# A change to a kernel

A Trainium2 kernel in raw Bass. Each change is traced through the code before it is run; then its result is given, and at the end why.

## The reference

~~~python
import numpy as np
import jax
import jax.numpy as jnp
def _softmax(x, axis=-1):
    return jax.nn.softmax(x, axis=axis)
def _gelu(x):
    return jax.nn.gelu(x, approximate=True)
def _silu(x):
    return jax.nn.silu(x)
def _sigmoid(x):
    return jax.nn.sigmoid(x)
def _layernorm(x, axis=-1, eps=1e-05):
    m = jnp.mean(x, axis=axis, keepdims=True)
    v = jnp.var(x, axis=axis, keepdims=True)
    return (x - m) / jnp.sqrt(v + eps)
def _scatter_add(tgt, idx, src, axis=0):
    return tgt.at[idx].add(src)
def _segment_sum(src, seg, n):
    return jax.ops.segment_sum(src, seg, n)
kernel_name = 'mk_adj_preln_d1_adj_r2_b4b1c4'
def setup_inputs(seed: int=0):
    np.random.seed(seed)
    _w = jnp.asarray
    def _rec_inputs():
        import jax
        import jax.numpy as jnp
        _gk = jax.random.key(seed)
        x = 7.22e-05 + 1 * jax.random.normal(jax.random.fold_in(_gk, 1), (8, 2048, 128), jnp.float32)
        _a = jax.random.bernoulli(jax.random.fold_in(_gk, 2), 0.00390625, (2048, 2048))
        _a = jnp.logical_or(_a, jnp.swapaxes(_a, -1, -2))
        _a = jnp.logical_or(_a, jnp.eye(2048, dtype=bool))
        _af = _a.astype(jnp.float32)
        _af = _af * jax.random.uniform(jax.random.fold_in(_gk, 3), (2048, 2048), jnp.float32, 0.05, 0.119748)
        adj = _af
        return (x, adj)
    x, adj = _rec_inputs()
    def _L0_gnn_setup():
        import jax, jax.numpy as jnp
        import numpy as np
        B, N, F_IN, F_OUT = (8, 2048, 128, 128)
        key = jax.random.key(seed)
        k1, k2, k3 = jax.random.split(key, 3)
        H = jax.random.normal(k1, (B, N, F_IN), dtype=jnp.float32)
        W = jax.random.normal(k2, (F_IN, F_OUT), dtype=jnp.float32) * (1.0 / np.sqrt(F_IN))
        A = jax.random.normal(k3, (N, N), dtype=jnp.float32) * (1.414 * np.sqrt(2.0 / (N + N)))
        return {'H': H, 'W': W, 'A': A}
    _L0_gnn_all = _L0_gnn_setup()
    _L0_gnn_in = {k: v for k, v in _L0_gnn_all.items() if k in ('W',)}
    del _L0_gnn_all
    return {'x': x, 'adj': adj, 'L0_gnn_W': _L0_gnn_in['W']}
def reference(x, adj, L0_gnn_W):
    import jax
    import jax.numpy as jnp
    def _L0_gnn_ref(H, W, A):
        import jax, jax.numpy as jnp
        import numpy as np
        B, N, F_IN, F_OUT = (8, 2048, 128, 128)
        HW = jnp.einsum('bnf,fo->bno', H, W)
        A_norm = jax.nn.relu((A + A.T) * 0.5)
        D = jnp.sum(A_norm, axis=1)
        D_safe = jnp.where(D > 0, D, 1.0)
        d_inv_sqrt = jnp.where(D > 0, D_safe ** (-0.5), 0.0)
        DAD = d_inv_sqrt[:, None] * A_norm * d_inv_sqrt[None, :]
        L_norm = jnp.eye(N, dtype=H.dtype) - DAD
        out = jnp.einsum('nm,bmo->bno', L_norm, HW)
        return jax.nn.relu(out)
    h = jnp.maximum(_layernorm(x, axis=-1), 0.0)
    x = x + _L0_gnn_ref(h, L0_gnn_W, adj)
    return x
_drawn_inputs = setup_inputs
def setup_inputs(seed=0):
    import zlib
    import numpy as np
    out = dict(_drawn_inputs(seed))
    spreads = {}
    factors = {}
    for name, (base, spread) in spreads.items():
        noise = np.random.default_rng([zlib.crc32(name.encode()), seed]).standard_normal(out[name].shape)
        drawn = base * np.exp(spread * noise) if base else spread * noise
        out[name] = jnp.asarray(drawn.astype(out[name].dtype))
    for name, factor in factors.items():
        out[name] = (out[name] * factor).astype(out[name].dtype)
    return out
~~~

## The kernel

This version passes the check below.

~~~python
from contextlib import ExitStack
import concourse.bass as bass
from concourse import mybir
ALU = mybir.AluOpType
ACT = mybir.ActivationFunctionType
F32 = mybir.dt.float32
F16 = mybir.dt.float16
P = 128
LN_EPS = 1e-5
LO_UP = 2048.0
G_UP = 512.0
def gnn_kernel(nc: bass.Bass, x: bass.AP, adj: bass.AP, W: bass.AP, out: bass.AP):
    B, N, F = x.shape
    NB = N // P
    CW = 512
    BPC = CW // P
    NCH = N // CW
    ROWS, COLS, XLN, DIAG = 3, 2, 5, 3
    HALF = NB // 2
    assert F == P and B % 2 == 0 and NB % BPC == 0
    row_at, col_at, at = [], [], 0
    for s in range(ROWS):
        row_at.append(at)
        at += (NB - s) * P
    for s in range(COLS):
        col_at.append(at)
        at += (NB - 1 - s) * P
    STAGE = at
    def blocks_of(first):
        return [(j, min(BPC, NB - j)) for j in range(first, NB, BPC)]
    t_before = [sum(len(blocks_of(s)) for s in range(k)) for k in range(NB + 1)]
    f_before = [sum(len(blocks_of(s + 1)) for s in range(k)) for k in range(NB + 1)]
    with ExitStack() as ctx:
        def sb(name, shape, dt):
            return ctx.enter_context(nc.sbuf_tensor(name, shape, dt))
        def psum(name, shape, dt):
            return ctx.enter_context(nc.psum_tensor(name, shape, dt))
        def sem(name):
            return ctx.enter_context(nc.semaphore(name))
        mat = sb("mat", [P, NB, 2, N], F16)
        stage = sb("stage", [P, STAGE], F32)
        xln = sb("xln", [P, XLN, 2, F], F32)
        g = sb("g", [P, 2, NB, 3, F], F16)
        diag = sb("diag", [P, DIAG, P], F32)
        norm2 = sb("norm2", [P, 2, F], F32)
        w_sb = sb("w_sb", [F, F], F32)
        ident = sb("ident", [P, P], F32)
        ident16 = sb("ident16", [P, P], F16)
        ones_hi = sb("ones_hi", [P, 1], F16)
        ones_lo = sb("ones_lo", [P, 1], F16)
        minus_half = sb("minus_half", [P, NB], F32)
        rowacc = sb("rowacc", [P, NB], F32)
        deg = sb("deg", [P, NB], F32)
        stats2 = sb("stats2", [P, NB, 2, 6], F32)
        mv2 = sb("mv2", [P, NB, 2, 2], F32)
        pre3 = sb("pre3", [P, NB, 3], F32)
        inv3 = sb("inv3", [P, NB, 3], F32)
        gain2 = sb("gain2", [P, NB, 2], F32)
        y_in = sb("y_in", [P, NB], F32)
        y_out = sb("y_out", [P, NB], F32)
        stats = sb("stats", [P, NB, 6], F32)
        mv = sb("mv", [P, NB, 2], F32)
        veps = sb("veps", [P, NB], F32)
        rstd = sb("rstd", [P, NB], F32)
        gain = sb("gain", [P, NB], F32)
        xs = stage[:, 0:2 * NB * F].rearrange("p (b t f) -> p b t f", b=2, t=NB)
        at = 2 * NB * F
        norm = stage[:, at:at + NB * F].rearrange("p (t f) -> p t f", t=NB)
        at += NB * F
        u_sb = stage[:, at:at + 2 * CW].rearrange("p (s n) -> p s n", s=2)
        at += 2 * CW
        o_sb = stage[:, at:at + 2 * CW].rearrange("p (s t f) -> p s t f", s=2, f=F)
        acc = psum("acc", [P, NCH, CW], F32)
        tp = psum("tp", [P, 2, CW], F32)
        ft = psum("ft", [P, BPC, 2, P], F16)
        dps = psum("dps", [P, CW], F32)
        ident_zero = sem("ident_zero")
        ident_done = sem("ident_done")
        ident16_done = sem("ident16_done")
        consts_done = sem("consts_done")
        w_here = sem("w_here")
        row_here = [sem(f"row_here{s}") for s in range(ROWS)]
        col_here = [sem(f"col_here{s}") for s in range(COLS)]
        xln_here = [sem(f"xln_here{s}") for s in range(XLN)]
        piece_here = [sem(f"piece_here{i}") for i in range(NCH)]
        adjT_ready = sem("adjT_ready")
        sum_done = sem("sum_done")
        relu_done = sem("relu_done")
        hi_done = sem("hi_done")
        lo_done = sem("lo_done")
        colsum_done = sem("colsum_done")
        deg_done = sem("deg_done")
        stats2_done = sem("stats2_done")
        mv2_done = sem("mv2_done")
        pre3_done = sem("pre3_done")
        inv3_done = sem("inv3_done")
        gain2_done = sem("gain2_done")
        norm2_done = sem("norm2_done")
        ghi2_done = sem("ghi2_done")
        glo2_done = sem("glo2_done")
        gneg2_done = sem("gneg2_done")
        diag_copied = sem("diag_copied")
        diag_done = sem("diag_done")
        diag_hi_done = sem("diag_hi_done")
        shell_done = sem("shell_done")
        matT_ready = sem("matT_ready")
        matT_stored = sem("matT_stored")
        y_done = sem("y_done")
        x_here = [sem(f"x_here{s}") for s in range(2)]
        acc_ready = sem("acc_ready")
        u_ready = sem("u_ready")
        uw_ready = sem("uw_ready")
        relu_out_done = sem("relu_out_done")
        add_done = sem("add_done")
        stored = [sem(f"stored{s}") for s in range(2)]
        stats_done = sem("stats_done")
        mv_done = sem("mv_done")
        veps_done = sem("veps_done")
        rstd_done = sem("rstd_done")
        gain_done = sem("gain_done")
        norm_done = sem("norm_done")
        ghi_done = sem("ghi_done")
        glo_done = sem("glo_done")
        gneg_done = sem("gneg_done")
        x_blocks = x.rearrange("b (t p) f -> b p t f", p=P)
        out_blocks = out.rearrange("b (t p) f -> b p t f", p=P)
        def row_part(k, j, n):
            o = row_at[k % ROWS] + (j - k) * P
            return stage[:, o:o + n * P]
        def col_part(k, j):
            o = col_at[k % COLS] + (j - k - 1) * P
            return stage[:, o:o + P]
        def row_loads(k):
            return k // ROWS + (k % ROWS != 0)
        def col_loads(k):
            return k // COLS + (k % COLS != 0)
        block = ctx.enter_context(nc.Block())
        @block.sync
        def _(sp):
            def load_shell(k):
                if k >= ROWS:
                    sp.wait_ge(lo_done, k - ROWS + 1)
                    sp.wait_ge(diag_copied, k - ROWS + 1)
                sp.dma_start(row_part(k, k, NB - k), adj[k * P:(k + 1) * P, k * P:N]).then_inc(row_here[k % ROWS], 16)
                if k + 1 < NB:
                    if k >= COLS:
                        sp.wait_ge(adjT_ready, t_before[k - COLS + 1])
                    dst = stage[:, col_at[k % COLS]:col_at[k % COLS] + (NB - 1 - k) * P]
                    sp.dma_start(dst.rearrange("p (j c) -> p j c", c=P),
                                 adj[(k + 1) * P:N, k * P:(k + 1) * P].rearrange("(j p) c -> p j c", p=P)
                                 ).then_inc(col_here[k % COLS], 16)
                load_xln(k)
            def load_xln(k):
                if k >= XLN:
                    sp.wait_ge(norm2_done, 2 * (k - XLN + 1))
                sp.dma_start(xln[:, k % XLN], x[0:2, k * P:(k + 1) * P, :].rearrange("b p f -> p b f")
                             ).then_inc(xln_here[k % XLN], 16)
            for i, (j, n) in enumerate(blocks_of(0)):
                sp.dma_start(row_part(0, j, n), adj[0:P, j * P:(j + n) * P]).then_inc(piece_here[i], 16)
                jc, nc_ = (1, n - 1) if j == 0 else (j, n)
                dst = stage[:, col_at[0] + (jc - 1) * P:col_at[0] + (jc - 1 + nc_) * P]
                sp.dma_start(dst.rearrange("p (j c) -> p j c", c=P),
                             adj[jc * P:(jc + nc_) * P, 0:P].rearrange("(j p) c -> p j c", p=P)
                             ).then_inc(piece_here[i], 16)
                if i == 0:
                    load_xln(0)
            for k in range(1, NB):
                load_shell(k)
                if k == 1:
                    sp.dma_start(w_sb[:, :], W).then_inc(w_here, 16)
            def load_x(b, par):
                for h in range(2):
                    ts = slice(h * HALF, (h + 1) * HALF)
                    sp.dma_start(xs[:, par, ts, :], x_blocks[b, :, ts, :]).then_inc(x_here[par], 16)
            sp.wait_ge(shell_done, NB)
            load_x(0, 0)
            load_x(1, 1)
            def store(b, j, par):
                sp.wait_ge(add_done, NCH * b + j + 1)
                sp.dma_start(out_blocks[b, :, j * BPC:(j + 1) * BPC, :], o_sb[:, par]).then_inc(stored[par], 16)
            for j in range(NCH):
                store(0, j, j % 2)
            with sp.Fori(0, B // 2 - 1) as i:
                for b, par in ((2 * i + 1, 1), (2 * i + 2, 0)):
                    sp.wait_ge(add_done, NCH * b)
                    load_x(b + 1, 1 - par)
                    for j in range(NCH):
                        store(b, j, j % 2)
            for j in range(NCH):
                store(B - 1, j, j % 2)
            for s in range(2):
                sp.wait_ge(stored[s], 16 * B * NCH // 2)
        @block.gpsimd
        def _(pool):
            nc.gpsimd.memset(ident[:, :], 0.0).then_inc(ident_zero, 1)
            pool.wait_ge(ident_zero, 1)
            nc.gpsimd.affine_select(out=ident[:, :], in_=ident[:, :], compare_op=ALU.not_equal, fill=1.0,
                                    base=0, pattern=[[-1, P]], channel_multiplier=1).then_inc(ident_done, 1)
            nc.gpsimd.memset(ones_hi[:, :], -LO_UP).then_inc(consts_done, 1)
            nc.gpsimd.memset(ones_lo[:, :], 1.0).then_inc(consts_done, 1)
            nc.gpsimd.memset(minus_half[:, :], -0.5).then_inc(consts_done, 1)
            pool.wait_ge(consts_done, 3)
            def copy_diag(k):
                pool.wait_ge(relu_done, k + 1)
                if k >= DIAG:
                    pool.wait_ge(shell_done, k - DIAG + 1)
                nc.gpsimd.tensor_scalar(diag[:, k % DIAG, :], row_part(k, k, 1), 1.0, 1.0, ALU.mult, ALU.mult
                                        ).then_inc(diag_copied, 1)
            def hi_half(k):
                if k + 1 < NB:
                    pool.wait_ge(relu_done, k + 1)
                    nc.gpsimd.tensor_scalar(mat[:, k, 0, (k + 1) * P:N], row_part(k, k + 1, NB - 1 - k),
                                            -1.0 / LO_UP, 1.0, ALU.mult, ALU.mult).then_inc(hi_done, 1)
            copy_diag(0)
            for k in range(NB):
                pool.wait_ge(mv2_done, k + 1)
                nc.gpsimd.tensor_scalar(pre3[:, k, 0:2], mv2[:, k, :, 1], LN_EPS, None, ALU.add
                                        ).then_inc(pre3_done, 1)
                pool.wait_ge(deg_done, k + 1)
                nc.gpsimd.tensor_scalar(pre3[:, k, 2:3], deg[:, k:k + 1], 0.0, deg[:, k:k + 1], ALU.is_le, ALU.add
                                        ).then_inc(pre3_done, 1)
                pool.wait_ge(pre3_done, 2 * k + 2)
                nc.gpsimd.tensor_tensor(inv3[:, k, :], pre3[:, k, :], minus_half[:, 0:3], ALU.pow
                                        ).then_inc(inv3_done, 1)
                pool.wait_ge(inv3_done, k + 1)
                nc.gpsimd.tensor_scalar(gain2[:, k, :], inv3[:, k, 0:2], inv3[:, k, 2:3], G_UP, ALU.mult, ALU.mult
                                        ).then_inc(gain2_done, 1)
                if k == 0:
                    hi_half(0)
                if k + 1 < NB:
                    hi_half(k + 1)
                pool.wait_ge(ghi2_done, k + 1)
                nc.gpsimd.tensor_scalar(g[:, :, k, 2, :], g[:, :, k, 0, :], -1.0 / LO_UP, 1.0, ALU.mult, ALU.mult
                                        ).then_inc(gneg2_done, 1)
                if k + 1 < NB:
                    copy_diag(k + 1)
            nc.gpsimd.tensor_scalar(y_in[:, :], inv3[:, :, 2], G_UP, 1.0, ALU.mult, ALU.mult).then_inc(y_done, 1)
            nc.gpsimd.tensor_scalar(y_out[:, :], inv3[:, :, 2], LO_UP / G_UP, 1.0, ALU.mult, ALU.mult
                                    ).then_inc(y_done, 1)
            pool.wait_ge(y_done, 2)
            def add_x(b, j, par):
                pool.wait_ge(relu_out_done, NCH * b + j + 1)
                o = o_sb[:, j % 2]
                nc.gpsimd.tensor_tensor(o, o, xs[:, par, j * BPC:(j + 1) * BPC, :], ALU.add).then_inc(add_done, 1)
            def gains(b):
                pool.wait_ge(mv_done, b - 1)
                nc.gpsimd.nop(nofuse=True)
                nc.gpsimd.tensor_scalar(veps[:, :], mv[:, :, 1], LN_EPS, None, ALU.add).then_inc(veps_done, 1)
                pool.wait_ge(veps_done, b - 1)
                nc.gpsimd.tensor_tensor(rstd[:, :], veps[:, :], minus_half[:, :], ALU.pow).then_inc(rstd_done, 1)
                pool.wait_ge(rstd_done, b - 1)
                nc.gpsimd.tensor_tensor(gain[:, :], rstd[:, :], y_in[:, :], ALU.mult).then_inc(gain_done, 1)
            def g_neg(b, h, par):
                pool.wait_ge(glo_done, 2 * (b - 2) + h + 1)
                nc.gpsimd.nop(nofuse=True)
                t = slice(h * HALF, (h + 1) * HALF)
                nc.gpsimd.tensor_scalar(g[:, par, t, 2, :], g[:, par, t, 0, :], -1.0 / LO_UP, 1.0,
                                        ALU.mult, ALU.mult).then_inc(gneg_done, 1)
            pool.wait_ge(x_here[0], 32)
            for j in range(NCH - 1):
                add_x(0, j, 0)
            with pool.Fori(0, B // 2 - 1) as i:
                for b, par in ((2 * i + 1, 1), (2 * i + 2, 0)):
                    add_x(b - 1, NCH - 1, 1 - par)
                    gains(b + 1)
                    pool.wait_ge(x_here[par], 32 * (i + 2 - par))
                    add_x(b, 0, par)
                    g_neg(b + 1, 0, 1 - par)
                    add_x(b, 1, par)
                    g_neg(b + 1, 1, 1 - par)
                    add_x(b, 2, par)
            add_x(B - 2, NCH - 1, 0)
            for j in range(NCH):
                add_x(B - 1, j, 1)
        @block.vector
        def _(dve):
            def sums(k, first=0, last=NCH):
                for i, (j, n) in list(enumerate(blocks_of(k)))[first:last]:
                    c = t_before[k] + i
                    if k == 0:
                        dve.wait_ge(piece_here[i], 32)
                    elif i == 0:
                        dve.wait_ge(row_here[k % ROWS], 16 * row_loads(k))
                    dve.wait_ge(adjT_ready, c + 1)
                    nc.vector.tensor_tensor(row_part(k, j, n), row_part(k, j, n), tp[:, c % 2, 0:n * P], ALU.add
                                            ).then_inc(sum_done, 1)
            def statistics2(k):
                dve.wait_ge(xln_here[k % XLN], 16 * (k // XLN + 1))
                for b in range(2):
                    nc.vector.bn_stats(stats2[:, k, b, :], xln[:, k % XLN, b, :]).then_inc(stats2_done, 1)
                dve.wait_ge(stats2_done, 2 * k + 2)
                nc.vector.bn_aggr(mv2[:, k, 0, :], stats2[:, k, 0, :])
                nc.vector.bn_aggr(mv2[:, k, 1, :], stats2[:, k, 1, :]).then_inc(mv2_done, 1)
            def lo_half(k):
                if k + 1 < NB:
                    dve.wait_ge(hi_done, k + 1)
                    nc.vector.scalar_tensor_tensor(
                        out=mat[:, k, 1, (k + 1) * P:N], in0=mat[:, k, 0, (k + 1) * P:N], scalar=LO_UP,
                        in1=row_part(k, k + 1, NB - 1 - k), op0=ALU.mult, op1=ALU.add).then_inc(lo_done, 1)
            def finish_norm(k):
                d = diag[:, k % DIAG, :]
                dve.wait_ge(gain2_done, k + 1)
                for b in range(2):
                    nc.vector.tensor_scalar(norm2[:, b, :], xln[:, k % XLN, b, :], mv2[:, k, b, 0:1],
                                            gain2[:, k, b:b + 1], ALU.subtract, ALU.mult).then_inc(norm2_done, 1)
                dve.wait_ge(diag_copied, k + 1)
                nc.vector.scalar_tensor_tensor(out=d, in0=ident[:, :], scalar=pre3[:, k, 2:3], in1=d,
                                               op0=ALU.mult, op1=ALU.subtract).then_inc(diag_done, 1)
            def finish_lo(k):
                d = diag[:, k % DIAG, :]
                dve.wait_ge(ghi2_done, k + 1)
                nc.vector.scalar_tensor_tensor(out=g[:, :, k, 1, :], in0=norm2[:, :, :], scalar=0.0,
                                               in1=g[:, :, k, 0, :], op0=ALU.max, op1=ALU.subtract
                                               ).then_inc(glo2_done, 1)
                dve.wait_ge(diag_hi_done, k + 1)
                nc.vector.scalar_tensor_tensor(
                    out=mat[:, k, 1, k * P:(k + 1) * P], in0=mat[:, k, 0, k * P:(k + 1) * P], scalar=LO_UP,
                    in1=d, op0=ALU.mult, op1=ALU.subtract).then_inc(shell_done, 1)
            dve.wait_ge(ident_done, 1)
            nc.vector.tensor_copy(ident16[:, :], ident[:, :]).then_inc(ident16_done, 1)
            statistics2(0)
            sums(0)
            sums(1, 0, 2)
            finish_norm(0)
            sums(1, 2)
            lo_half(0)
            finish_lo(0)
            sums(2)
            lo_half(1)
            for k in range(NB - 1):
                statistics2(k + 1)
                if k + 3 < NB:
                    sums(k + 3, 0, 2)
                finish_norm(k + 1)
                if k + 3 < NB:
                    sums(k + 3, 2)
                finish_lo(k + 1)
                if k + 2 < NB:
                    lo_half(k + 2)
            def layernorm(b, b_index, par):
                dve.wait_ge(x_here[par], 32 * (b_index + 1))
                for t in range(NB):
                    i = nc.vector.bn_stats(stats[:, t, :], xs[:, par, t, :])
                i.then_inc(stats_done, 1)
                dve.wait_ge(stats_done, b - 1)
                nc.vector.nop(nofuse=True)
                for t in range(NB):
                    i = nc.vector.bn_aggr(mv[:, t, :], stats[:, t, :])
                i.then_inc(mv_done, 1)
                dve.wait_ge(gain_done, b - 1)
                for h in range(2):
                    for t in range(HALF):
                        tt = h * HALF + t
                        i = nc.vector.tensor_scalar(norm[:, tt, :], xs[:, par, tt, :], mv[:, tt, 0:1],
                                                    gain[:, tt:tt + 1], ALU.subtract, ALU.mult)
                    i.then_inc(norm_done, 1)
                    dve.wait_ge(ghi_done, 2 * (b - 2) + h + 1)
                    ts = slice(h * HALF, (h + 1) * HALF)
                    nc.vector.scalar_tensor_tensor(out=g[:, par, ts, 1, :], in0=norm[:, ts, :], scalar=0.0,
                                                   in1=g[:, par, ts, 0, :], op0=ALU.max, op1=ALU.subtract
                                                   ).then_inc(glo_done, 1)
            with dve.Fori(0, B // 2 - 1) as i:
                layernorm(2 * i + 2, i + 1, 0)
                layernorm(2 * i + 3, i + 1, 1)
        @block.scalar
        def _(act):
            def relu(k):
                act.wait_ge(sum_done, t_before[k + 1])
                r = row_part(k, k, NB - k)
                nc.scalar.activation(r, r, ACT.Relu, scale=0.5 * LO_UP, accum_out=rowacc[:, k:k + 1]
                                     ).then_inc(relu_done, 1)
            def mirror(k, i):
                if i < len(blocks_of(k + 1)):
                    j, n = blocks_of(k + 1)[i]
                    act.wait_ge(matT_ready, f_before[k] + i + 1)
                    nc.scalar.activation(mat[:, j:j + n, :, k * P:(k + 1) * P], ft[:, 0:n], ACT.Copy
                                         ).then_inc(matT_stored, 1)
            def degree(k):
                act.wait_ge(relu_done, k + 1)
                if k == 0:
                    nc.scalar.activation(deg[:, 0:1], rowacc[:, 0:1], ACT.Copy).then_inc(deg_done, 1)
                else:
                    act.wait_ge(colsum_done, k)
                    nc.scalar.activation(deg[:, k:k + 1], dps[:, k:k + 1], ACT.Identity, bias=rowacc[:, k:k + 1]
                                         ).then_inc(deg_done, 1)
            def finish(k):
                act.wait_ge(norm2_done, 2 * k + 2)
                nc.scalar.activation(g[:, :, k, 0, :], norm2[:, :, :], ACT.Relu).then_inc(ghi2_done, 1)
                act.wait_ge(diag_done, k + 1)
                nc.scalar.activation(mat[:, k, 0, k * P:(k + 1) * P], diag[:, k % DIAG, :], ACT.Copy,
                                     scale=1.0 / LO_UP).then_inc(diag_hi_done, 1)
            relu(0)
            degree(0)
            finish(0)
            relu(1)
            for k in range(NB):
                if k + 1 < NB:
                    degree(k + 1)
                if k + 2 < NB:
                    relu(k + 2)
                mirror(k, 0)
                mirror(k, 1)
                if k + 1 < NB:
                    finish(k + 1)
                mirror(k, 2)
                mirror(k, 3)
            def u_copy(c, j):
                act.wait_ge(acc_ready, c + 1)
                nc.scalar.activation(u_sb[:, j % 2], acc[:, j, :], ACT.Copy).then_inc(u_ready, 1)
            def relu_out(c, j, first_users):
                act.wait_ge(uw_ready, c + 1)
                if first_users is not None:
                    act.wait_ge(stored[j % 2], 16 * first_users)
                for t in range(BPC):
                    i = nc.scalar.activation(o_sb[:, j % 2, t, :], tp[:, j % 2, t * P:(t + 1) * P], ACT.Relu,
                                             scale=y_out[:, j * BPC + t:j * BPC + t + 1])
                i.then_inc(relu_out_done, 1)
            act.wait_ge(y_done, 2)
            u_copy(0, 0)
            u_copy(1, 1)
            for j in range(2, NCH):
                act.wait_ge(uw_ready, j - 1)
                u_copy(j, j)
                relu_out(j - 2, j - 2, None)
            relu_out(NCH - 2, NCH - 2, 1)
            def g_hi(b, h, par):
                act.wait_ge(norm_done, 2 * (b - 2) + h + 1)
                ts = slice(h * HALF, (h + 1) * HALF)
                if h == 0:
                    act.wait_ge(acc_ready, NCH * (b - 1))
                nc.scalar.activation(g[:, par, ts, 0, :], norm[:, ts, :], ACT.Relu).then_inc(ghi_done, 1)
            def batch(b, par, ln):
                for j in range(NCH):
                    if ln and j >= NCH - 2:
                        g_hi(b + 1, j - (NCH - 2), 1 - par)
                    c = NCH * b + j
                    act.wait_ge(uw_ready, c - 1)
                    u_copy(c, j)
                    relu_out(c - 1, (j - 1) % NCH, 2 * b + (j - 1) // 2)
            with act.Fori(0, B // 2 - 1) as i:
                batch(2 * i + 1, 1, True)
                batch(2 * i + 2, 0, True)
            batch(B - 1, 1, False)
            relu_out(NCH * B - 1, NCH - 1, (NCH * B - 1) // 2)
        @block.tensor
        def _(pe):
            def adj_transposes(k, i, j, n):
                c = t_before[k] + i
                if k == 0:
                    pe.wait_ge(piece_here[i], 32)
                elif i == 0:
                    pe.wait_ge(row_here[k % ROWS], 16 * row_loads(k))
                    if k + 1 < NB:
                        pe.wait_ge(col_here[k % COLS], 16 * col_loads(k))
                if c >= 2:
                    pe.wait_ge(sum_done, c - 1)
                for b in range(n):
                    src = row_part(k, k, 1) if j + b == k else col_part(k, j + b)
                    t = nc.tensor.transpose(tp[:, c % 2, b * P:(b + 1) * P], src, ident[:, :])
                t.then_inc(adjT_ready, 1)
            def mat_transposes(k, i, j, n):
                c = f_before[k] + i
                if c >= 1:
                    pe.wait_ge(matT_stored, c)
                for b in range(n):
                    for h in range(2):
                        t = nc.tensor.transpose(ft[:, b, h, :], mat[:, k, h, (j + b) * P:(j + b + 1) * P],
                                                ident16[:, :])
                t.then_inc(matT_ready, 1)
            def column_sums(k):
                pe.wait_ge(lo_done, k + 1)
                if k >= 1:
                    pe.wait_ge(deg_done, k + 1)
                for j in range(k + 1, NB):
                    for h, ones in ((0, ones_hi), (1, ones_lo)):
                        m = nc.tensor.matmul(dps[:, j:j + 1], mat[:, k, h, j * P:(j + 1) * P], ones[:, :],
                                             start=(k == 0 and j == 1 and h == 0), stop=False,
                                             skip_group_check=True)
                m.then_inc(colsum_done, 1)
            def products(m, j, par):
                cols = slice(j * CW, (j + 1) * CW)
                nc.tensor.matmul(acc[:, j, :], g[:, par, m, 0, :], mat[:, m, 0, cols], start=(m == 0), stop=False)
                nc.tensor.matmul(acc[:, j, :], g[:, par, m, 1, :], mat[:, m, 0, cols], start=False, stop=False)
                return nc.tensor.matmul(acc[:, j, :], g[:, par, m, 2, :], mat[:, m, 1, cols],
                                        start=False, stop=(m == NB - 1))
            def times_w(c, j, ordinary):
                pe.wait_ge(u_ready, c + 1)
                if ordinary:
                    pe.wait_ge(relu_out_done, c - 1)
                for t in range(BPC):
                    i = nc.tensor.matmul(tp[:, j % 2, t * P:(t + 1) * P], u_sb[:, j % 2, t * P:(t + 1) * P],
                                         w_sb[:, :], start=True, stop=True)
                i.then_inc(uw_ready, 1)
            pe.wait_ge(ident_done, 1)
            pe.wait_ge(ident16_done, 1)
            pe.wait_ge(consts_done, 2)
            for k in range(3):
                for i, (j, n) in enumerate(blocks_of(k)):
                    adj_transposes(k, i, j, n)
                if k == 1:
                    column_sums(0)
            for k in range(NB):
                if k >= 1:
                    pe.wait_ge(matT_stored, f_before[k])
                pe.wait_ge(glo2_done, k + 1)
                pe.wait_ge(gneg2_done, k + 1)
                pe.wait_ge(shell_done, k + 1)
                ahead = blocks_of(k + 3) if k + 3 < NB else []
                mirror = blocks_of(k + 1)
                for j in range(NCH):
                    last = products(k, j, 0)
                    if k == NB - 1:
                        last.then_inc(acc_ready, 1)
                        if j == 1:
                            pe.wait_ge(w_here, 16)
                        if j >= 1:
                            times_w(j - 1, j - 1, j - 1 >= 2)
                    if j < len(ahead):
                        adj_transposes(k + 3, j, *ahead[j])
                    if j < len(mirror):
                        mat_transposes(k, j, *mirror[j])
                if k + 2 < NB:
                    column_sums(k + 1)
            def batch(b, par, waits_for_g=True):
                for j in range(NCH):
                    c = NCH * b + j
                    pe.wait_ge(u_ready, c - NCH + 1)
                    for m in range(NB):
                        if waits_for_g and j == 0 and m % HALF == 0:
                            pe.wait_ge(glo_done, 2 * (b - 2) + m // HALF + 1)
                            pe.wait_ge(gneg_done, 2 * (b - 2) + m // HALF + 1)
                        last = products(m, j, par)
                    last.then_inc(acc_ready, 1)
                    times_w(c - 1, (j - 1) % NCH, True)
            batch(1, 1, waits_for_g=False)
            with pe.Fori(1, B // 2) as i:
                batch(2 * i, 0)
                batch(2 * i + 1, 1)
            times_w(NCH * B - 1, NCH - 1, True)
_INS = ['x', 'adj', 'L0_gnn_W']
_OUTS = [((8, 2048, 128), 'float32')]
def kernel(**inputs):
    import numpy as _np
    import concourse.bacc as _bacc
    from concourse import mybir as _mybir
    from concourse.bass_utils import run_bass_kernel_spmd as _run
    nc = _bacc.Bacc("TRN2", target_bir_lowering=False, num_devices=1)
    arrays, args = {}, []
    for name in _INS:
        a = _np.ascontiguousarray(inputs[name])
        arrays[f"in_{name}_dram"] = a
        args.append(nc.dram_tensor(f"in_{name}_dram", a.shape, _mybir.dt.from_np(a.dtype), kind="ExternalInput").ap())
    for i, (shape, dtype) in enumerate(_OUTS):
        dt = _mybir.dt.from_np(_np.dtype(dtype))
        args.append(nc.dram_tensor(f"out_{i}_dram", shape, dt, kind="ExternalOutput").ap())
    gnn_kernel(nc, *args)
    r = _run(nc, [arrays], core_ids=[0])
    got = tuple(r.results[0][f"out_{i}_dram"] for i in range(len(_OUTS)))
    return got[0]
~~~

## The check

Each version is built for the chip and then run in the instruction-level simulator with its race detector on. The run must end, and the outputs must be finite and agree with the reference within bounds. A version can fail by a data race, a semaphore race, a deadlock, NaN or inf, wrong values, a read of memory that it has not written, or a refusal by the build. The simulator fills memory that was never written with NaN and refuses most reads of bytes that still belong to an earlier tile. The race detector takes semaphore waits and drains, with what follows from them, as order. Queue order serves between TensorE's matmuls and transposes, except in the row-tile case below; on another engine it does not order a compute instruction's write after an earlier compute instruction's read, whatever the distance. It also counts as data races, when nothing orders them, two engines on one PSUM bank and 32-partition quadrant, reads included; two matmuls from different row tiles of one tiling mode into one bank and quadrant; and two Pool instructions in which different Q7 cores both read or both write the same 16 partitions, the cores being counted from each operand's start partition. A wait on an engine's compute instruction covers its earlier compute instructions. Most reads of SBUF or PSUM bytes last written under another tensor's name are refused, padding included.

## Change 1, to the kernel above

~~~diff
--- before.py
+++ after.py
@@ -15,7 +15,7 @@
     CW = 512
     BPC = CW // P
     NCH = N // CW
-    ROWS, COLS, XLN, DIAG = 3, 2, 5, 3
+    ROWS, COLS, XLN, DIAG = 4, 2, 5, 3
     HALF = NB // 2
     assert F == P and B % 2 == 0 and NB % BPC == 0
     row_at, col_at, at = [], [], 0
@@ -49,6 +49,7 @@
         ones_hi = sb("ones_hi", [P, 1], F16)
         ones_lo = sb("ones_lo", [P, 1], F16)
         minus_half = sb("minus_half", [P, NB], F32)
+        colacc = sb("colacc", [P, NB], F32)
         rowacc = sb("rowacc", [P, NB], F32)
         deg = sb("deg", [P, NB], F32)
         stats2 = sb("stats2", [P, NB, 2, 6], F32)
@@ -72,8 +73,7 @@
         o_sb = stage[:, at:at + 2 * CW].rearrange("p (s t f) -> p s t f", s=2, f=F)
         acc = psum("acc", [P, NCH, CW], F32)
         tp = psum("tp", [P, 2, CW], F32)
-        ft = psum("ft", [P, BPC, 2, P], F16)
-        dps = psum("dps", [P, CW], F32)
+        ft = psum("ft", [P, 2, BPC, 2, P], F16)
         ident_zero = sem("ident_zero")
         ident_done = sem("ident_done")
         ident16_done = sem("ident16_done")
@@ -88,7 +88,8 @@
         relu_done = sem("relu_done")
         hi_done = sem("hi_done")
         lo_done = sem("lo_done")
-        colsum_done = sem("colsum_done")
+        colsum_ready = sem("colsum_ready")
+        colacc_done = sem("colacc_done")
         deg_done = sem("deg_done")
         stats2_done = sem("stats2_done")
         mv2_done = sem("mv2_done")
@@ -134,6 +135,24 @@
             return k // ROWS + (k % ROWS != 0)
         def col_loads(k):
             return k // COLS + (k % COLS != 0)
+        uses = []
+        for k in range(2):
+            uses += [("T", k, i) for i in range(len(blocks_of(k)))]
+        uses.append(("C", 0, 0))
+        uses += [("T", 2, i) for i in range(len(blocks_of(2)))]
+        for k in range(NB):
+            if k + 3 < NB:
+                uses += [("T", k + 3, i) for i in range(len(blocks_of(k + 3)))]
+            if k + 2 < NB:
+                uses.append(("C", k + 1, 0))
+        use_of = {u: n for n, u in enumerate(uses)}
+        def tp_free(pe, n):
+            if n >= 2:
+                kind, k, i = uses[n - 2]
+                if kind == "T":
+                    pe.wait_ge(sum_done, t_before[k] + i + 1)
+                else:
+                    pe.wait_ge(colacc_done, k + 1)
         block = ctx.enter_context(nc.Block())
         @block.sync
         def _(sp):
@@ -199,7 +218,8 @@
             nc.gpsimd.memset(ones_hi[:, :], -LO_UP).then_inc(consts_done, 1)
             nc.gpsimd.memset(ones_lo[:, :], 1.0).then_inc(consts_done, 1)
             nc.gpsimd.memset(minus_half[:, :], -0.5).then_inc(consts_done, 1)
-            pool.wait_ge(consts_done, 3)
+            nc.gpsimd.memset(colacc[:, :], 0.0).then_inc(consts_done, 1)
+            pool.wait_ge(consts_done, 4)
             def copy_diag(k):
                 pool.wait_ge(relu_done, k + 1)
                 if k >= DIAG:
@@ -216,6 +236,11 @@
                 pool.wait_ge(mv2_done, k + 1)
                 nc.gpsimd.tensor_scalar(pre3[:, k, 0:2], mv2[:, k, :, 1], LN_EPS, None, ALU.add
                                         ).then_inc(pre3_done, 1)
+                pool.wait_ge(relu_done, k + 1)
+                if k >= 1:
+                    pool.wait_ge(colacc_done, k)
+                nc.gpsimd.tensor_tensor(deg[:, k:k + 1], rowacc[:, k:k + 1], colacc[:, k:k + 1], ALU.add
+                                        ).then_inc(deg_done, 1)
                 pool.wait_ge(deg_done, k + 1)
                 nc.gpsimd.tensor_scalar(pre3[:, k, 2:3], deg[:, k:k + 1], 0.0, deg[:, k:k + 1], ALU.is_le, ALU.add
                                         ).then_inc(pre3_done, 1)
@@ -282,8 +307,15 @@
                     elif i == 0:
                         dve.wait_ge(row_here[k % ROWS], 16 * row_loads(k))
                     dve.wait_ge(adjT_ready, c + 1)
-                    nc.vector.tensor_tensor(row_part(k, j, n), row_part(k, j, n), tp[:, c % 2, 0:n * P], ALU.add
+                    bank = use_of["T", k, i] % 2
+                    nc.vector.tensor_tensor(row_part(k, j, n), row_part(k, j, n), tp[:, bank, 0:n * P], ALU.add
                                             ).then_inc(sum_done, 1)
+            def add_colsums(k):
+                if k == 0:
+                    dve.wait_ge(consts_done, 4)
+                dve.wait_ge(colsum_ready, k + 1)
+                c = colacc[:, k + 1:NB]
+                nc.vector.tensor_tensor(c, c, tp[:, use_of["C", k, 0] % 2, k + 1:NB], ALU.add).then_inc(colacc_done, 1)
             def statistics2(k):
                 dve.wait_ge(xln_here[k % XLN], 16 * (k // XLN + 1))
                 for b in range(2):
@@ -325,9 +357,12 @@
             sums(1, 2)
             lo_half(0)
             finish_lo(0)
+            add_colsums(0)
             sums(2)
             lo_half(1)
             for k in range(NB - 1):
+                if k >= 1:
+                    add_colsums(k)
                 statistics2(k + 1)
                 if k + 3 < NB:
                     sums(k + 3, 0, 2)
@@ -372,17 +407,10 @@
             def mirror(k, i):
                 if i < len(blocks_of(k + 1)):
                     j, n = blocks_of(k + 1)[i]
-                    act.wait_ge(matT_ready, f_before[k] + i + 1)
-                    nc.scalar.activation(mat[:, j:j + n, :, k * P:(k + 1) * P], ft[:, 0:n], ACT.Copy
+                    c = f_before[k] + i
+                    act.wait_ge(matT_ready, c + 1)
+                    nc.scalar.activation(mat[:, j:j + n, :, k * P:(k + 1) * P], ft[:, c % 2, 0:n], ACT.Copy
                                          ).then_inc(matT_stored, 1)
-            def degree(k):
-                act.wait_ge(relu_done, k + 1)
-                if k == 0:
-                    nc.scalar.activation(deg[:, 0:1], rowacc[:, 0:1], ACT.Copy).then_inc(deg_done, 1)
-                else:
-                    act.wait_ge(colsum_done, k)
-                    nc.scalar.activation(deg[:, k:k + 1], dps[:, k:k + 1], ACT.Identity, bias=rowacc[:, k:k + 1]
-                                         ).then_inc(deg_done, 1)
             def finish(k):
                 act.wait_ge(norm2_done, 2 * k + 2)
                 nc.scalar.activation(g[:, :, k, 0, :], norm2[:, :, :], ACT.Relu).then_inc(ghi2_done, 1)
@@ -390,12 +418,9 @@
                 nc.scalar.activation(mat[:, k, 0, k * P:(k + 1) * P], diag[:, k % DIAG, :], ACT.Copy,
                                      scale=1.0 / LO_UP).then_inc(diag_hi_done, 1)
             relu(0)
-            degree(0)
             finish(0)
             relu(1)
             for k in range(NB):
-                if k + 1 < NB:
-                    degree(k + 1)
                 if k + 2 < NB:
                     relu(k + 2)
                 mirror(k, 0)
@@ -445,38 +470,36 @@
         @block.tensor
         def _(pe):
             def adj_transposes(k, i, j, n):
-                c = t_before[k] + i
+                use = use_of["T", k, i]
                 if k == 0:
                     pe.wait_ge(piece_here[i], 32)
                 elif i == 0:
                     pe.wait_ge(row_here[k % ROWS], 16 * row_loads(k))
                     if k + 1 < NB:
                         pe.wait_ge(col_here[k % COLS], 16 * col_loads(k))
-                if c >= 2:
-                    pe.wait_ge(sum_done, c - 1)
+                tp_free(pe, use)
                 for b in range(n):
                     src = row_part(k, k, 1) if j + b == k else col_part(k, j + b)
-                    t = nc.tensor.transpose(tp[:, c % 2, b * P:(b + 1) * P], src, ident[:, :])
+                    t = nc.tensor.transpose(tp[:, use % 2, b * P:(b + 1) * P], src, ident[:, :])
                 t.then_inc(adjT_ready, 1)
             def mat_transposes(k, i, j, n):
                 c = f_before[k] + i
-                if c >= 1:
-                    pe.wait_ge(matT_stored, c)
+                if c >= 2:
+                    pe.wait_ge(matT_stored, c - 1)
                 for b in range(n):
                     for h in range(2):
-                        t = nc.tensor.transpose(ft[:, b, h, :], mat[:, k, h, (j + b) * P:(j + b + 1) * P],
+                        t = nc.tensor.transpose(ft[:, c % 2, b, h, :], mat[:, k, h, (j + b) * P:(j + b + 1) * P],
                                                 ident16[:, :])
                 t.then_inc(matT_ready, 1)
             def column_sums(k):
                 pe.wait_ge(lo_done, k + 1)
-                if k >= 1:
-                    pe.wait_ge(deg_done, k + 1)
+                use = use_of["C", k, 0]
+                tp_free(pe, use)
                 for j in range(k + 1, NB):
                     for h, ones in ((0, ones_hi), (1, ones_lo)):
-                        m = nc.tensor.matmul(dps[:, j:j + 1], mat[:, k, h, j * P:(j + 1) * P], ones[:, :],
-                                             start=(k == 0 and j == 1 and h == 0), stop=False,
-                                             skip_group_check=True)
-                m.then_inc(colsum_done, 1)
+                        m = nc.tensor.matmul(tp[:, use % 2, j:j + 1], mat[:, k, h, j * P:(j + 1) * P], ones[:, :],
+                                             start=(h == 0), stop=(h == 1))
+                m.then_inc(colsum_ready, 1)
             def products(m, j, par):
                 cols = slice(j * CW, (j + 1) * CW)
                 nc.tensor.matmul(acc[:, j, :], g[:, par, m, 0, :], mat[:, m, 0, cols], start=(m == 0), stop=False)
~~~

### Trace

1. The diff in order.
 - `ROWS` 3→4: `row_at`, `col_at`, `STAGE`, `row_here`, `row_loads` and the reuse waits follow it.
 - New SBUF `colacc` [P,16] F32.
 - PSUM: `dps` goes and `ft` gains a leading 2.
 - Semaphores: `colsum_done` becomes `colsum_ready` and `colacc_done`.
 - New `uses`, `use_of`, `tp_free` allot the two `tp` banks.
 - Pool: `memset` of `colacc`, wait 4, and the `deg` add.
 - DVE: `sums` picks its bank by `use_of`; new `add_colsums`.
 - ACT: `mirror` reads `ft[:, c % 2]`; `degree` goes.
 - PE: `adj_transposes`, `mat_transposes` and `column_sums` are rebanked.

2. SBUF bytes per partition. `mat` is 131072. `stage` has rows 16+15+14+13=58 and columns 15+14=29, so 87 blocks of 512, 44544. With `xln` 5120, `g` 24576, `diag` 1536 and `norm2` 1024 this is 207872. `w_sb`, `ident`, `ident16` add 1280, the two ones vectors 64 if padded, `minus_half`, `colacc`, `rowacc`, `deg` 256: 209472. `stats2` 768, `mv2` 256, `pre3` and `inv3` 384, `gain2` 128, `y_in` and `y_out` 128, `stats` 384, `mv` 128, and the last three 192 give 211840. The Trainium skill's SBUF page puts the usable space near 208 KiB, 212992. It fits by about 1,000.

3. PSUM: `acc` 4 banks, `tp` 2, `ft` 2·4·2·128·2 = 4096 bytes, 2 banks. Total 8, exactly full, with each `ft` half in its own bank.

4. Row slots. The starts are now 0, 2048, 3968, 5760, and the columns start at 7424 and 9344. Load 3 goes to fresh slot 3 and `row_loads(3)`=1; load 4 goes to slot 0 and `row_loads(4)`=1, since shell 0 uses `piece_here`; load 15 goes to slot 3 with count 4, from 3, 7, 11, 15. Load k waits `lo_done` and `diag_copied` ≥ k-3, which covers shell k-4: `lo_half` waits `hi_done`, which rests on `relu_done`, sums and transposes. One slot never has two loads in flight.

5. Does the second phase overlap a row slot still being read? `xs` (0..4096) loads after `shell_done` 16. `norm` (4096..6144) covers shell 15's block at 5760; DVE waited `diag_copied` 16 before that. `u_sb` (6144..7168) lies over the tails of shells 3, 7, 11, long drained before `y_done`. `o_sb` (7168..8192) covers the tail of shell 3 and the start of column slot 0, whose shell 14 PE transposed before its own first `times_w`. All are ordered.

6. `uses` against PE order. Blocks per shell are 4,4,4,4,3,... The list is T0 (0–3), T1 (4–7), C0 (8), T2 (9–12), T3 (13–16), C1 (17), and onward. PE issues T0, T1, `column_sums(0)`, T2, then per trip T(k+3) and `column_sums(k+1)` under the same conditions. The tail is T15, C13, C14. The orders agree.

7. Bank release. Use n waits for the drain of n-2. C0 (use 8) waits for T1 block 2, `sum_done` 7. T2 block 1 (use 10) waits `colacc_done` 1. C1 (17) waits for T3 block 2, `sum_done` 15. C13 waits C12, `colacc_done` 13; C14 waits T15's sum. DVE readers wait `adjT_ready` or `colsum_ready`, incremented by the last PE instruction of the use. No PE write meets a DVE read in one bank.

8. Does `times_w(0)` hit `tp` while `add_colsums(14)` still reads? In trip 15 PE waits `shell_done` 16. That is `finish_lo(15)`, later on DVE than `add_colsums(14)`, so the wait covers it.

9. Accumulation. Each column does h=0 with `start=True`, then h=1. The PSUM page says `first_mm` clears the bank's bits and leaves data alone, so finished columns survive, and h=1 adds to a bit just set. Columns k+1..15 are written, exactly those `tp[:, ..., k + 1:NB]` reads. Old transpose data is overwritten.

10. `colacc` ordering. The memset precedes DVE's `consts_done` 4. `add_colsums(k)` reads what `add_colsums(k-1)` wrote on DVE, and the VectorE page warns that DRAIN does not protect this. Is there a wait between? `statistics2` issues later DVE instructions and waits their `stats2_done`, covering it for k≥2. For k=1 `statistics2(1)` in trip 0 does it after `add_colsums(0)`. Pool reads column k after `colacc_done` k while DVE may write k+1 and up: disjoint bytes.

11. `deg` on Pool: operands are SBUF fp32 only, legal for GpSimd. `rowacc` is guarded by `relu_done` k+1, and the read of `deg` waits `deg_done` k+1. Column 0 reads the memset zero. Every contribution from rows 0..k-1 is present at `colacc_done` k, so the sum equals the old one up to fp32 rounding.

12. Removed waits. ACT's `degree` waits guarded only `rowacc`, `dps` and `deg`. PE's `deg_done` wait guarded the ACT read of `dps`, which is gone. DVE rewriting `norm2` after its own `finish_lo` read is covered by the `stats2_done` wait; ACT's read is covered by `gain2_done`, as Pool waited `ghi2_done`.

13. `ft`: transpose c waits `matT_stored` ≥ c-1, meaning stores 0..c-2, the previous user of bank c%2. ACT reads c while PE writes c+1 in the other bank. PE still waits `f_before[k]` before the products.

14. Is there a cycle at the start? `finish_norm(0)` needs gain 0, from `deg` 0, from relu(0), from `sum_done` 4: present. C0 needs `lo_half(0)`, issued before `add_colsums(0)`. `sums(2)` needs T2 block 1, which needs `colacc_done` 1, issued just before.

15. Middle trip, DVE k=5. `add_colsums(5)` needs C5, the end of PE trip 4. That trip needs `shell_done` 5 (DVE trip 3), T7 drained by `sums(7)` (DVE trip 4), `lo_done` 6 (`lo_half(5)`, trip 3), and `mirror(4, 0)`, which ACT issues before `finish(5)`. `finish(5)` needs `finish_norm(5)` in DVE trip 4, whose gain needs `colacc_done` 5, issued first in that trip. Nothing points forward. At k=14, C14 follows PE trip 13, which has no T; DVE trip 13 supplies `shell_done` 15 only for PE trip 14. No cycle.

16. Semaphores: `colsum_ready` is raised only by PE, `colacc_done` only by DVE, `deg_done` only by Pool. `consts_done` reaches 4 from Pool alone, and PE's wait for 2 still covers the two ones memsets.

17. Weighing: no fault was found. The riskiest new access is the shared use of `tp` by the column sums, with start flags and DVE reads; `tp_free(pe, use)` with `uses` in PE order closes it. The remaining risk is the tight SBUF and PSUM space. The forecast is a pass.

Verdict before the run: it passes the check (chance of passing: 89 in 100).

### Result

The version passed the check.

## Why change 1 passed

A near version deadlocked:

~~~text
DeadlockException: Deadlock detected!
simulate(): machine quiescent with 42 timeline(s) still parked — deadlock:
  core 0 I-1243: parked on SemWait { wait: SyncWait { sync_type: semaphore, id: 121, ant_name: Some("sum_done"), wait_mode: sem_ge_imm, wait_value: Some(12), wait_reg: None }, receive_overhead_ns: 8 }
  core 0 I-1710: parked on SemWait { wait: SyncWait { sync_type: semaphore, id: 126, ant_name: Some("colacc_done"), wait_mode: sem_ge_imm, wait_value: Some(1), wait_reg: None }, receive_overhead_ns: 29 }
[cut]
~~~

From that version to this one:

~~~diff
--- before.py
+++ after.py
@@ -358,8 +358,10 @@
             lo_half(0)
             finish_lo(0)
+            add_colsums(0)
             sums(2)
             lo_half(1)
             for k in range(NB - 1):
-                add_colsums(k)
+                if k >= 1:
+                    add_colsums(k)
                 statistics2(k + 1)
                 if k + 3 < NB:
~~~

In this change the column sums share the two `tp` banks with the adjacency transposes, so PE may run only as far as DVE drains `tp` in the order of `uses`. It is tightest at the start. C0 is use 8 and block 1 of shell 2 is use 10, so `tp_free` makes that block wait for `colacc_done` 1. DVE issues `add_colsums(0)` before `sums(2)`, so the release comes before the wait for that block, `adjT_ready` 10.

The near version ran `add_colsums(k)` first in trip 0 of the loop, after `sums(2)`. DVE then stopped in `sums(2)` at `adjT_ready` 10, PE stopped at `colacc_done` 1, and the add that raises it stood behind DVE's wait. The message shows a wait for `colacc_done` 1 (likely PE before use 10) and one for `sum_done` 12, likely `relu(2)`, since `t_before[3]` is 12.

From trip 1 on, `add_colsums(k)` heads the trip and `sums(k + 3)` follows, the order in which PE issues C(k) and T(k+3). The deciding rule is the code's own: use n waits for the drain of n-2, so DVE must drain each use before it waits for the use two places later in `uses`, or any after that.

On a chip. No chip run of this version is shown, and a pass in the simulator leaves that open.

The trace in hindsight. The forecast was right. Step 14 decided it: `sums(2)` needs block 1 of shell 2, which needs `colacc_done` 1, and `add_colsums(0)` is issued just before; the near version's message shows that very wait unmet. Steps 6 and 7 gave the bank numbers behind it, and step 15 carried the order to a middle trip and the end. The result settles the doubt about tight space: 211840 bytes and 8 PSUM banks were accepted.

To carry over. When a new kind of use joins a rotation of two PSUM banks, list the uses in the producer's order and check that the draining engine issues its reads in that same order, above all in the prologue before the loop.
